# Slot one-hot sums of the dense blocks: two scaled fp16 weight parts in place of three bf16 parts, with a new PSUM layout, a ScalarE/VectorE evacuation and a range guard

A Trainium2 kernel in Tile, reviewed for correctness before it was run.

## The reference

~~~python
import numpy as np
import jax
import jax.numpy as jnp
def _softmax(x, axis=-1):
    return jax.nn.softmax(x, axis=axis)
def _gelu(x):
    return jax.nn.gelu(x, approximate=True)
def _silu(x):
    return jax.nn.silu(x)
def _sigmoid(x):
    return jax.nn.sigmoid(x)
def _layernorm(x, axis=-1, eps=1e-05):
    m = jnp.mean(x, axis=axis, keepdims=True)
    v = jnp.var(x, axis=axis, keepdims=True)
    return (x - m) / jnp.sqrt(v + eps)
def _scatter_add(tgt, idx, src, axis=0):
    return tgt.at[idx].add(src)
def _segment_sum(src, seg, n):
    return jax.ops.segment_sum(src, seg, n)
kernel_name = 'mk_gnn_preln_d1_gnn_r16_d8cdef'
def setup_inputs(seed: int=0):
    np.random.seed(seed)
    _w = jnp.asarray
    def _rec_inputs():
        import jax
        import jax.numpy as jnp
        _gk = jax.random.key(seed)
        x = -0.0002117 + 1 * jax.random.normal(jax.random.fold_in(_gk, 1), (625, 512), jnp.float32)
        _s = jax.random.randint(jax.random.fold_in(_gk, 2), (10000,), 0, 625, jnp.int32)
        _d = jax.random.randint(jax.random.fold_in(_gk, 3), (10000,), 0, 625, jnp.int32)
        _loop = jnp.arange(625, dtype=jnp.int32)
        src = jnp.concatenate([_s, _d, _loop])
        dst = jnp.concatenate([_d, _s, _loop])
        _o = jnp.argsort(dst, stable=True)
        src = src[_o]
        dst = dst[_o]
        edge_type_4 = jax.random.randint(jax.random.fold_in(_gk, 12), (20625,), 0, 4, jnp.int32)
        edge_weight = jax.random.uniform(jax.random.fold_in(_gk, 13), (20625,), jnp.float32, 0.0, 0.999995)
        return (x, src, dst, edge_type_4, edge_weight)
    x, src, dst, edge_type_4, edge_weight = _rec_inputs()
    def _L0_gnn_setup():
        import jax, jax.numpy as jnp
        import numpy as np
        DIM = 512
        NUM_REL = 4
        N_NODES = 3125
        N_EDGES = 10000
        def _layer_norm(x, g, b, eps=1e-05):
            mu = jnp.mean(x, axis=-1, keepdims=True)
            var = jnp.mean((x - mu) ** 2, axis=-1, keepdims=True)
            return (x - mu) * jax.lax.rsqrt(var + eps) * g + b
        key = jax.random.key(seed)
        ks = jax.random.split(key, 16)
        s = 1.0 / np.sqrt(DIM)
        inp = {'x': jax.random.normal(ks[0], (N_NODES, DIM), jnp.float32), 'edge_index': jax.random.randint(ks[1], (2, N_EDGES), 0, N_NODES, jnp.int32), 'edge_type': jax.random.randint(ks[2], (N_EDGES,), 0, NUM_REL, jnp.int32), 'edge_weight': jax.random.uniform(ks[3], (N_EDGES,), jnp.float32), 'W_self': jax.random.uniform(ks[4], (DIM, DIM), jnp.float32, -s, s), 'b_self': jnp.zeros((DIM,), jnp.float32), 'W_rel': jax.random.uniform(ks[5], (NUM_REL, DIM, DIM), jnp.float32, -s, s), 'b_rel': jnp.zeros((NUM_REL, DIM), jnp.float32), 'ln1_g': jnp.ones((DIM,), jnp.float32), 'ln1_b': jnp.zeros((DIM,), jnp.float32), 'ln2_g': jnp.ones((DIM,), jnp.float32), 'ln2_b': jnp.zeros((DIM,), jnp.float32), 'W_ffn1': jax.random.uniform(ks[6], (DIM, 2 * DIM), jnp.float32, -s, s), 'b_ffn1': jnp.zeros((2 * DIM,), jnp.float32), 'W_ffn2': jax.random.uniform(ks[7], (2 * DIM, DIM), jnp.float32, -1.0 / np.sqrt(2 * DIM), 1.0 / np.sqrt(2 * DIM)), 'b_ffn2': jnp.zeros((DIM,), jnp.float32)}
        return inp
    _L0_gnn_all = _L0_gnn_setup()
    _L0_gnn_in = {k: v for k, v in _L0_gnn_all.items() if k in ('W_self', 'b_self', 'W_rel', 'b_rel', 'ln1_g', 'ln1_b', 'ln2_g', 'ln2_b', 'W_ffn1', 'b_ffn1', 'W_ffn2', 'b_ffn2')}
    del _L0_gnn_all
    return {'x': x, 'src': src, 'dst': dst, 'edge_type_4': edge_type_4, 'edge_weight': edge_weight, 'L0_gnn_W_self': _L0_gnn_in['W_self'], 'L0_gnn_b_self': _L0_gnn_in['b_self'], 'L0_gnn_W_rel': _L0_gnn_in['W_rel'], 'L0_gnn_b_rel': _L0_gnn_in['b_rel'], 'L0_gnn_ln1_g': _L0_gnn_in['ln1_g'], 'L0_gnn_ln1_b': _L0_gnn_in['ln1_b'], 'L0_gnn_ln2_g': _L0_gnn_in['ln2_g'], 'L0_gnn_ln2_b': _L0_gnn_in['ln2_b'], 'L0_gnn_W_ffn1': _L0_gnn_in['W_ffn1'], 'L0_gnn_b_ffn1': _L0_gnn_in['b_ffn1'], 'L0_gnn_W_ffn2': _L0_gnn_in['W_ffn2'], 'L0_gnn_b_ffn2': _L0_gnn_in['b_ffn2']}
def reference(x, src, dst, edge_type_4, edge_weight, L0_gnn_W_self, L0_gnn_b_self, L0_gnn_W_rel, L0_gnn_b_rel, L0_gnn_ln1_g, L0_gnn_ln1_b, L0_gnn_ln2_g, L0_gnn_ln2_b, L0_gnn_W_ffn1, L0_gnn_b_ffn1, L0_gnn_W_ffn2, L0_gnn_b_ffn2):
    import jax
    import jax.numpy as jnp
    def _L0_gnn_ref(x, edge_index, edge_type, edge_weight, W_self, b_self, W_rel, b_rel, ln1_g, ln1_b, ln2_g, ln2_b, W_ffn1, b_ffn1, W_ffn2, b_ffn2):
        import jax, jax.numpy as jnp
        import numpy as np
        DIM = 512
        NUM_REL = 4
        N_NODES = 3125
        N_EDGES = 10000
        def _layer_norm(x, g, b, eps=1e-05):
            mu = jnp.mean(x, axis=-1, keepdims=True)
            var = jnp.mean((x - mu) ** 2, axis=-1, keepdims=True)
            return (x - mu) * jax.lax.rsqrt(var + eps) * g + b
        n = x.shape[0]
        src, dst = (edge_index[0], edge_index[1])
        xs = x[src]
        total_msg = jnp.zeros_like(xs)
        for r in range(NUM_REL):
            w_r = jnp.where(edge_type == r, edge_weight, 0.0)
            total_msg = total_msg + (xs @ W_rel[r] + b_rel[r]) * w_r[:, None]
        agg = jax.ops.segment_sum(total_msg, dst, num_segments=n)
        deg = jax.ops.segment_sum(edge_weight, dst, num_segments=n)
        agg = agg / jnp.maximum(deg, 1.0)[:, None]
        h = x @ W_self + b_self + agg
        x1 = _layer_norm(x + h, ln1_g, ln1_b)
        ffn = jax.nn.gelu(x1 @ W_ffn1 + b_ffn1, approximate=False) @ W_ffn2 + b_ffn2
        out = _layer_norm(x1 + ffn, ln2_g, ln2_b)
        return out
    edge_index = jnp.stack([src, dst])
    h = jnp.maximum(_layernorm(x, axis=-1), 0.0)
    x = x + _L0_gnn_ref(h, edge_index, edge_type_4, edge_weight, L0_gnn_W_self, L0_gnn_b_self, L0_gnn_W_rel, L0_gnn_b_rel, L0_gnn_ln1_g, L0_gnn_ln1_b, L0_gnn_ln2_g, L0_gnn_ln2_b, L0_gnn_W_ffn1, L0_gnn_b_ffn1, L0_gnn_W_ffn2, L0_gnn_b_ffn2)
    return x
_drawn_inputs = setup_inputs
def setup_inputs(seed=0):
    import zlib
    import numpy as np
    out = dict(_drawn_inputs(seed))
    spreads = {'L0_gnn_b_self': (0.0, 0.1),
     'L0_gnn_b_rel': (0.0, 0.1),
     'L0_gnn_ln1_g': (1.0, 0.2),
     'L0_gnn_ln1_b': (0.0, 0.1),
     'L0_gnn_ln2_g': (1.0, 0.2),
     'L0_gnn_ln2_b': (0.0, 0.1),
     'L0_gnn_b_ffn1': (0.0, 0.417),
     'L0_gnn_b_ffn2': (0.0, 0.1)}
    factors = {}
    for name, (base, spread) in spreads.items():
        noise = np.random.default_rng([zlib.crc32(name.encode()), seed]).standard_normal(out[name].shape)
        drawn = base * np.exp(spread * noise) if base else spread * noise
        out[name] = jnp.asarray(drawn.astype(out[name].dtype))
    for name, factor in factors.items():
        out[name] = (out[name] * factor).astype(out[name].dtype)
    return out
~~~

## The kernel before

This version passed the check below.

Parts that the change does not touch are left out, as marked.

~~~python
from contextlib import ExitStack
import math
import concourse.bass as bass
import concourse.tile as tile
from concourse import mybir
from concourse.masks import make_identity
from concourse._compat import with_exitstack
F32 = mybir.dt.float32
F32R = mybir.dt.float32r
I32 = mybir.dt.int32
BF16 = mybir.dt.bfloat16
AF = mybir.ActivationFunctionType
ALU = mybir.AluOpType
P = 128
EG = 6
TILES = 6
SLOTS = 64
class EdgePlan:
    def __init__(self, n_nodes, nb):
        self.dense = tuple(range(nb - 2))
        self.inner = [b for b in range(nb) if b not in self.dense]
        self.each = -(-n_nodes // nb)
        assert self.each < P
        self.first = [b * self.each for b in range(nb)]
        self.size = [min(self.each, n_nodes - n) for n in self.first]
class Plan:
    class Op:
        pass
    def __init__(self, buffers, free=None, behind=1.0):
        self.buffers, self.ops, self.free, self.behind = dict(buffers), [], dict(free or {}), behind
    def op(self, engine, us, fn, after=(), take=(), give=(), lag=0.08, rank=None, order=False, level=None, at=0.0, shared=False):
        o = Plan.Op()
        o.engine, o.us, o.fn, o.take, o.give, o.lag, o.rank, o.level = engine, us, fn, list(take), list(give), lag, rank, level
        o.least, o.shared = at, shared
        if engine == "PE":
            o.lag = max(lag, self.behind)
        o.after = [(a, a.us if order and a.engine == engine else a.us + (0.0 if a.engine == engine == "PE" else a.lag))
                   for a in after if a is not None]
        o.n, o.at, o.nexts = len(self.ops), None, []
        for a, _ in o.after:
            a.nexts.append(o)
# ... lines 42 to 89 left out
def gnn_layer(ctx, tc, x, edges, edge_groups, firsts, fourths, windows, w_self, w_rel, w_ffn1, w_ffn2, brel_in, rows_in, cols_in, out, n_edges):
    nc = tc.nc
    N, D = out.shape
    R = w_rel.shape[0]
    F = w_ffn1.shape[1]
    NT = edges.shape[2]
    NB = -(-N // P)
    NP = NB * P
    KD = D // P
    KF = F // P
    EPS = 1e-5
    BASE = 4095
    DOWN = (1.0 - 2.0 ** -13) / BASE
    UP = float(BASE + 1)
    ep = EdgePlan(N, NB)
    NG = ep.each
    NC = R * NB
    OUTER = ep.dense
    inner = ep.inner
    B0 = inner[0]
    ND = len(OUTER)
    INNER = len(inner)
    SL = windows.shape[1] // 4
    GROUPS = INNER * TILES
    ROOM = TILES * P
    PE, DVE, ACT, POOL, SP = (getattr(mybir.EngineType, n) for n in ("PE", "DVE", "Activation", "Pool", "SP"))
    const = ctx.enter_context(tc.tile_pool(name="const", bufs=1))
    work = ctx.enter_context(tc.tile_pool(name="work", bufs=4))
    dram = ctx.enter_context(tc.tile_pool(name="dram", bufs=1, space=bass.MemoryType.DRAM))
    ps = ctx.enter_context(tc.tile_pool(name="ps", bufs=8, space=bass.MemoryType.PSUM))
    ROWS = 51
    def row(name, dtype=F32, shape=(P, D)):
        return const.tile(list(shape), dtype, tag="row", name=name, bufs=ROWS)
    def bank(name, shape=(P, D), dtype=F32):
        return ps.tile(list(shape), dtype, tag="ps", name=name)
    class Carved:
        def __init__(self, tag, words):
            self.tile, self.n = const.tile([P, words], F32, tag=tag, name=f"{tag}_first"), 0
        def take(self, *dims, dtype=F32):
            n = -(-math.prod(dims) * (2 if dtype == BF16 else 4) // 4)
            assert self.n + n <= self.tile.shape[1]
            ap = self.tile[:, self.n:self.n + n]
            self.n += n
            if dtype != F32:
                ap = ap.bitcast(dtype)
            names = "abcde"[:len(dims)]
            if len(dims) == 1:
                return ap
            return ap.rearrange(f"p ({' '.join(names)}) -> p {' '.join(names)}", **dict(zip(names[1:], dims[1:])))
    early, late, hot = Carved("w1", KD * F), Carved("rows", 4 * D), Carved("w2", KF * D)
    xs = const.tile([P, NB, D], F32, tag="xs", name="xs")
    brel = const.tile([P, D], F32, name="brel")
    brel_4 = const.tile([P, D], F32R, name="brel_4")
    cols = const.tile([P, KF + 2 * KD], F32, name="cols")
    bf1, g1_T, b1_T = cols[:, :KF], cols[:, KF:KF + KD], cols[:, KF + KD:]
    bself_bc, bf2_bc = row("bself"), row("bf2")
    first_of_tile = early.take(NT, dtype=I32)
    def load_x(to, b0, b1, queue=nc.sync):
        queue.dma_start(to[:, b0:b1, :], bass.AP(tensor=x.tensor, offset=x.offset + b0 * NG * D,
                                                   ap=[[D, P], [NG * D, b1 - b0], [1, D]]))
    def load_rows(to, i0, i1):
        nc.sync.dma_start(to, bass.AP(tensor=rows_in.tensor, offset=rows_in.offset + i0 * D,
                                      ap=[[0, P], [1, (i1 - i0) * D]]))
    raw = {}
# ... lines 154 to 164 left out
    load_x(xs, 3, NB)
    any_ = nc.const_aps.tensor(1.0, [P, D], BF16)
    ident = const.tile([P, P], F32, name="ident")
    make_identity(nc, ident)
    ones = const.tile([P, 1], F32, name="ones")
    nc.vector.memset(ones, 1.0)
    half = const.tile([P, 1], F32, name="half")
    nc.vector.memset(half, -0.5)
    eps = const.tile([P, 1], F32, name="eps")
    nc.vector.memset(eps, EPS)
    gelu_of = const.tile([P, 1], F32, name="gelu_of")
    valid = const.tile([P, 1], F32, name="valid")
    n_groups = const.tile([P, INNER, 3], F32, name="n_groups")
    counts = const.tile([P, 2, INNER], BF16, name="counts")
    pads = const.tile([P, INNER], BF16, name="pads")
    ends_g = const.tile([P, 2, INNER], F32, name="ends_g")
    at_g = const.tile([P, GROUPS], F32, name="at_g")
    first_g = const.tile([P, GROUPS], I32, name="first_g")
    step_g = const.tile([P, TILES], F32, name="step_g")
    groups = const.tile([P, GROUPS, 4, EG], I32, name="groups")
    group_f = const.tile([P, GROUPS, 3, EG], F32, name="group_f")
    row_g = const.tile([P, GROUPS, EG], I32, name="row_g")
    wide_g = const.tile([P, GROUPS, EG], F32, name="wide_g")
    up_to = const.tile([P, P], BF16, name="up_to")
    all_of = const.tile([P, P], BF16, name="all_of")
    numbers = early.take(ROOM)
    past = early.take(INNER, ROOM, dtype=BF16)
    wgt_g = const.tile([P, GROUPS, EG - 1], F32, name="wgt_g")
    node_row = const.tile([P, NP], F32, name="node_row")
    TB = 8
    TP = 2
    HB = NC * 2
    UNIT = SL // 4
    QT = 4
    node_f = const.tile([P, NB], F32, name="node_f")
    ident_b = const.tile([P, P], BF16, name="ident_b")
    grid = const.tile([P, NG, TB], BF16, name="grid")
    keys = const.tile([P, HB, TP], BF16, name="keys")
    lows = [hot.take(UNIT // TB, P, TB, dtype=BF16) for _ in range(2)]
    highs = [hot.take(UNIT // TP, 3 * HB, TP, dtype=BF16) for _ in range(2)]
    eqs = const.tile([P, UNIT // TP, HB, TP], BF16, name="eqs")
    def node_constants():
        place = work.tile([P, 1], F32, tag="place", name="place", bufs=1)
        nc.gpsimd.iota(place, pattern=[[0, 1]], base=0, channel_multiplier=1, allow_small_or_imprecise_dtypes=True)
        nc.gpsimd.memset(node_f, 2.0 * N)
        for b in range(NB):
            n = ep.size[b]
            nc.vector.tensor_scalar(node_f[:n, b:b + 1], place[:n], float(ep.first[b]), None, op0=ALU.add)
    def hot_constants():
        nc.gpsimd.iota(keys, pattern=[[1, HB], [0, TP]], base=0, channel_multiplier=0,
                       allow_small_or_imprecise_dtypes=True)
        for t in lows:
            nc.gpsimd.memset(t[:, :, NG:NG + 1, :], 1.0)
            nc.gpsimd.memset(t[:, :, NG + 1:, :], 0.0)
        nc.gpsimd.iota(grid, pattern=[[1, NG], [0, TB]], base=0, channel_multiplier=0,
                       allow_small_or_imprecise_dtypes=True)
    def row_constants():
        nc.gpsimd.iota(node_row, pattern=[[1, NP]], base=0, channel_multiplier=0,
                       allow_small_or_imprecise_dtypes=True)
        nc.gpsimd.iota(numbers, pattern=[[1, ROOM]], base=0, channel_multiplier=0,
                       allow_small_or_imprecise_dtypes=True)
        nc.gpsimd.iota(step_g, pattern=[[EG * P, TILES]], base=0, channel_multiplier=EG,
                       allow_small_or_imprecise_dtypes=True)
        nc.gpsimd.memset(all_of, 1.0)
        nc.gpsimd.memset(up_to, 1.0)
        nc.gpsimd.affine_select(up_to, up_to, pattern=[[1, P]], base=0, channel_multiplier=-1,
                                compare_op=ALU.is_ge, fill=0.0)
    def aggregate(st, name):
        n = st.shape[0]
        t = work.tile([P, 4], F32, tag="mv", name=f"mv_{name}", bufs=6)
# ... lines 235 to 252 left out
    z_first = const.tile([P, NB, D], F32, tag="z", name="z_first")
    z = Late(lambda: const.tile([P, NB, D], F32, tag="z", name="z"))
    rx = const.tile([P, NB, 2], F32, name="rx")
    def turned_tile(b, name, dtype=F32):
        if b < NB - 1:
            return const.tile([P, KD, 2 * P], dtype, tag="T", name=f"{name}_{b}", bufs=NB // 2)
        return const.tile([P, KD, P], dtype, tag="T1", name=f"{name}_{b}")
# ... lines 260 to 262 left out
    table = dram.tile([R * NP, D], F32, name="table")
    kept = {}
    def bias_rows():
        n = (P - NG) * D
        nc.sync.dma_start(bass.AP(tensor=table.tensor, offset=table.offset + NG * D, ap=[[NP * D, R], [P * D, NB], [1, n]]),
                          bass.AP(tensor=brel_in.tensor, offset=brel_in.offset, ap=[[n, R], [0, NB], [1, n]]))
    def new_rows(c):
        kept[c] = row(f"m_{c}")
        nc.sync.dma_start(kept[c][NG:NG + 1, :], brel_in[c // NB:c // NB + 1, :D])
    def store_rows(c):
        row0, n = c * P, NG // 16 * 16
        nc.sync.dma_start(table[row0:row0 + n, :], kept[c][:n])
        nc.sync.dma_start(table[row0 + n:row0 + NG, :], kept[c][n:NG])
    n_out = const.tile([1, 1], I32, name="n_out")
    NEAR = 1.5 * 2.0 ** 23
    def blocks_of(out, of):
        nc.vector.tensor_scalar(out, of, 1.0 / NG, 0.5 / NG - 0.5, op0=ALU.mult, op1=ALU.add)
        nc.vector.tensor_scalar(out, out, NEAR, None, op0=ALU.add)
        nc.vector.tensor_scalar(out, out, -NEAR, None, op0=ALU.add)
    cnt = const.tile([P, 1], F32, name="cnt")
    def count_outside():
        nc.vector.tensor_scalar(n_groups[:, :, 2], ends_g[:, 0, :], float(ROOM), None, op0=ALU.is_gt)
        nc.vector.reduce_sum(cnt, n_groups[:, :, 2], axis=mybir.AxisListType.X)
        nc.vector.tensor_sub(cnt, cnt, valid)
    def total_outside():
        pcnt = bank("pcnt")
        nc.tensor.matmul(pcnt[0:1, 0:1], cnt, ones, start=True, stop=True)
        nc.vector.tensor_scalar(n_out, pcnt[0:1, 0:1], float(n_edges), None, op0=ALU.add)
    N4 = fourths.shape[1]
    rdeg = const.tile([P, NB], F32, name="rdeg")
    found = early.take(ND, NT)
    before = const.tile([P, 4, NB], F32, name="before")
    at_i = const.tile([P, 2, NB], I32, name="at_i")
    at_f = const.tile([P, 2, NB], F32, name="at_f")
    ends = early.take(NB, max(SL, N4))
    ends_1 = early.take(NT)
    dst_4 = early.take(NB, N4, dtype=I32)
    win = late.take(NB, 4, SL, dtype=I32)
    def before_node(out, of, n, a, e):
        nc.vector.tensor_tensor(found[:, :e - a, :n], of, node_f[:, a:e].unsqueeze(2).to_broadcast([P, e - a, n]), op=ALU.is_lt)
        nc.vector.reduce_sum(out[:, a:e], found[:, :e - a, :n], axis=mybir.AxisListType.X)
    def rows_of(table_, at, to, a, e):
        for b in range(a, e):
            nc.gpsimd.indirect_dma_start(out=to(b), out_offset=None, in_=table_[:, :],
                                         in_offset=bass.IndirectOffsetOnAxis(ap=at[:, b:b + 1], axis=0))
    def find_tiles(a, e):
        if a == 0:
            nc.vector.tensor_copy(ends_1, first_of_tile)
        before_node(before[:, 0, :], ends_1.unsqueeze(1).to_broadcast([P, e - a, NT]), NT, a, e)
        nc.vector.tensor_scalar(at_f[:, 0, a:e], before[:, 0, a:e], -1.0, 0.0, op0=ALU.add, op1=ALU.max)
        nc.vector.tensor_copy(at_i[:, 0, a:e], at_f[:, 0, a:e])
    def rows_of_tiles(a, e):
        rows_of(fourths, at_i[:, 0, :], lambda b: dst_4[:, b, :], a, e)
    def find_windows(a, e):
        nc.vector.tensor_copy(ends[:, a:e, :N4], dst_4[:, a:e])
        before_node(before[:, 1, :], ends[:, a:e, :N4], N4, a, e)
        nc.vector.scalar_tensor_tensor(before[:, 1, a:e], at_f[:, 0, a:e], float(N4), before[:, 1, a:e],
                                       op0=ALU.mult, op1=ALU.add)
        nc.vector.tensor_scalar(at_f[:, 1, a:e], before[:, 1, a:e], -1.0, 0.0, op0=ALU.add, op1=ALU.max)
        nc.vector.tensor_copy(at_i[:, 1, a:e], at_f[:, 1, a:e])
    def rows_of_windows(a, e):
        rows_of(windows, at_i[:, 1, :], lambda b: win[:, b, :, :].rearrange("p f s -> p (f s)"), a, e)
    slot_w = early.take(NB, SL)
    ends_w = ends[:, :, :SL]
    slot_f = early.take(4, ND, SL)
    fields = const.tile([P, ND, 5, 2, SL], BF16, name="fields")
    turned_fields = {}
    def slot_weights(a, e):
        n = e - a
        on = found[:, :n, :SL]
        nc.vector.tensor_copy(ends_w[:, a:e], win[:, a:e, 1, :])
        nc.vector.tensor_tensor(on, ends_w[:, a:e], node_f[:, a:e].unsqueeze(2).to_broadcast([P, n, SL]), op=ALU.is_equal)
        nc.vector.tensor_mul(slot_w[:, a:e], on, win[:, a:e, 3, :].bitcast(F32))
        nc.vector.reduce_sum(before[:, 3, a:e], on, axis=mybir.AxisListType.X)
    def slot_degrees():
        nc.vector.reduce_sum(rdeg, slot_w, axis=mybir.AxisListType.X)
        nc.vector.reduce_sum(valid, before[:, 3, :], axis=mybir.AxisListType.X)
        nc.vector.tensor_scalar(rdeg, rdeg, 1.0, None, op0=ALU.max)
        nc.vector.reciprocal(rdeg, rdeg)
    def both(t):
        return t.unsqueeze(2).to_broadcast([P, ND, 2, SL])
    def slot_fields():
        src_, typ_, block, low = (slot_f[:, q] for q in range(4))
        rest = found[:, :ND, :SL]
        nc.vector.tensor_copy(src_, win[:, :ND, 0, :])
        nc.vector.tensor_copy(typ_, win[:, :ND, 2, :])
        blocks_of(block, src_)
        nc.vector.scalar_tensor_tensor(low, block, -float(NG), src_, op0=ALU.mult, op1=ALU.add)
        nc.vector.tensor_copy(fields[:, :, 0], both(low))
        nc.vector.scalar_tensor_tensor(fields[:, :, 1, 0], typ_, float(NB), block, op0=ALU.mult, op1=ALU.add)
        nc.vector.tensor_scalar(fields[:, :, 1, 1], fields[:, :, 1, 0], float(NC), None, op0=ALU.add)
        w = slot_w[:, :ND]
        nc.vector.tensor_copy(fields[:, :, 2], both(w))
        nc.vector.tensor_sub(rest, w, fields[:, :, 2, 0])
        nc.vector.tensor_copy(fields[:, :, 3], both(rest))
        nc.vector.tensor_sub(fields[:, :, 4], both(rest), fields[:, :, 3])
    deg_T = const.tile([P, INNER, P], F32R, name="deg_T")
    deg_4 = const.tile([P, INNER, 4, P // 4], F32, name="deg_4")
    def cleared():
        nc.vector.memset(deg_4, 0.0)
        nc.vector.memset(brel, 0.0)
    Q = P // 4
    HALF = slice(2 * Q, P)
# ... lines 366 to 370 left out
    deg = const.tile([P, INNER, R], F32, name="deg")
    def relation_degrees():
        typ_ = found[:, :INNER, :SL]
        of = slot_f.rearrange("p q b s -> p (q b s)")[:, :INNER * R * SL].rearrange("p (b r s) -> p b r s", b=INNER, r=R)
        nc.vector.tensor_copy(typ_, win[:, ND:, 2, :])
        for r in range(R):
            nc.vector.scalar_tensor_tensor(of[:, :, r, :], typ_, float(r), slot_w[:, ND:], op0=ALU.is_equal, op1=ALU.mult)
        nc.vector.reduce_sum(deg, of, axis=mybir.AxisListType.X)
        nc.vector.tensor_copy(deg_4[:, :, :, :R], deg.unsqueeze(2).to_broadcast([P, INNER, 4, R]))
    def turn_degrees(box):
        p = box["p"] = bank("deg_t")
        for n in range(INNER):
            nc.tensor.transpose(p[:, n * P:(n + 1) * P], deg_4[:, n].rearrange("p q r -> p (q r)"), ident)
    def high_degrees(box):
        box["p"] = box["p"][:, :INNER * P].rearrange("r (n p) -> r n p", p=P)
        nc.scalar.copy(deg_T, box["p"])
    def low_degrees(box):
        for q in (1, 3):
# ... lines 389 to 406 left out
    def groups_past(box):
        nc.vector.tensor_copy(ends_g.rearrange("p a n -> p (a n)"), box["p"][:, :2 * INNER])
        for n in range(INNER):
            nc.vector.tensor_scalar(past[:, n, :], numbers, ends_g[:, 0, n:n + 1], None, op0=ALU.is_ge)
    def sum_pads(box):
        p = box["q"] = bank("pads")
        for k in range(GROUPS):
            n, t = divmod(k, TILES)
            nc.tensor.matmul(p[:, k:k + 1], past[:, n, t * P:(t + 1) * P], pads[:, n:n + 1], start=True, stop=True)
    def first_of_groups(box):
        for n in range(INNER):
            at = slice(n * TILES, (n + 1) * TILES)
            nc.vector.scalar_tensor_tensor(at_g[:, at], box["q"][:, at], ends_g[:, 1, n:n + 1], step_g, op0=ALU.add, op1=ALU.add)
        nc.vector.tensor_scalar(first_g, at_g, float(n_edges), None, op0=ALU.min)
    def load_groups(k0, k1):
        for k in range(k0, k1):
            nc.gpsimd.indirect_dma_start(
                out=groups[:, k].rearrange("p f q -> p (f q)"), out_offset=None, in_=edge_groups[:, :],
                in_offset=bass.IndirectOffsetOnAxis(ap=first_g[:, k:k + 1], axis=0))
    def group_columns():
        nc.vector.tensor_copy(group_f, groups[:, :, 0:3, :])
        src_, dst_, typ_ = (group_f[:, :, f, :] for f in range(3))
        row_ = wide_g
        blocks_of(row_, src_)
        nc.vector.scalar_tensor_tensor(row_, row_, float(P - NG), src_, op0=ALU.mult, op1=ALU.add)
        nc.vector.scalar_tensor_tensor(row_g, typ_, float(NP), row_, op0=ALU.mult, op1=ALU.add)
        nc.vector.tensor_tensor(wgt_g, dst_[:, :, 1:], dst_[:, :, 0:1].to_broadcast([P, GROUPS, EG - 1]), op=ALU.is_equal)
        nc.vector.tensor_mul(wgt_g, wgt_g, groups[:, :, 3, 1:].bitcast(F32))
    sums_w = {}
    def turn_fields(d, box):
        p = box["p"] = bank(f"tf_{d}", (P, 5, P), BF16)
        for f in range(5):
            nc.tensor.transpose(p[:, f, :], fields[:, d, f].rearrange("p h s -> p (h s)"), ident_b)
    def copy_fields(d, box):
        t = turned_fields[d] = const.tile([P, 5 * SL], BF16, tag="turned", name=f"turned_{d}", bufs=3)
        keys_, parts = t[:, :2 * SL].rearrange("p (f s) -> p f s", f=2), t[:, 2 * SL:].rearrange("p (a f t) -> p a f t", f=3, t=TP)
        for h in range(2):
            at = slice(h * SL, (h + 1) * SL)
            nc.scalar.copy(keys_[at], box["p"][at, 0:2, h::2])
            nc.scalar.copy(parts[at].rearrange("p a f t -> p f a t"), box["p"][at, 2:5, h::2].rearrange("p f (a t) -> p f a t", t=TP))
    def slot_hots(d, u):
        nb_, np_ = UNIT // TB, UNIT // TP
        of = turned_fields[d][:, :2 * SL].rearrange("p (f s) -> p f s", f=2)[:, :, u * UNIT:(u + 1) * UNIT]
        parts = turned_fields[d][:, 2 * SL + 3 * u * UNIT:2 * SL + 3 * (u + 1) * UNIT].rearrange("p (b t) -> p b t", t=TP)
        low, high = lows[(4 * d + u) % 2], highs[(4 * d + u) % 2]
        def pairs(f):
            return of[:, f].rearrange("p (a t) -> p a t", t=TP).unsqueeze(2).to_broadcast([P, np_, HB, TP])
        nc.vector.tensor_tensor(low[:, :, :NG, :],
                                of[:, 0].rearrange("p (a t) -> p a t", t=TB).unsqueeze(2).to_broadcast([P, nb_, NG, TB]),
                                grid.unsqueeze(1).to_broadcast([P, nb_, NG, TB]), op=ALU.is_equal)
        nc.vector.tensor_tensor(eqs, pairs(1), keys.unsqueeze(1).to_broadcast([P, np_, HB, TP]), op=ALU.is_equal)
        nc.vector.tensor_mul(high.rearrange("p a (f b) t -> p a f b t", f=3),
                             eqs.unsqueeze(2).to_broadcast([P, np_, 3, HB, TP]),
                             parts.rearrange("p (a f) t -> p a f t", f=3).unsqueeze(3).to_broadcast([P, np_, 3, HB, TP]))
        return low, high
    def slot_sums(d, u, q, low, high):
        if u == q == 0:
            sums_w[OUTER[d]] = const.tile([P, NC, P], F32, tag="sums_w" if d < 2 else "xs", name=f"sums_w{d}",
                                          bufs=2 if d < 2 else 1)
        p = bank(f"bank_{d}_{u}_{q}")
        W = 3 * HB
        for i in range(QT):
            t = q * QT + i
            nc.tensor.matmul(p[:, i * W:(i + 1) * W], low[:, t // TB, :, t % TB], high[:, t // TP, :, t % TP],
                             start=True, stop=True)
        return p
    def empty_sums(d, u, q, p):
        n0 = 2 * (u * UNIT + q * QT)
        nc.vector.tensor_reduce(
            sums_w[OUTER[d]][:NG + 1, :, n0:n0 + 2 * QT].rearrange("p c (t h) -> p t h c", h=2),
            p[:NG + 1, :QT * 3 * HB].rearrange("p (t a h c) -> p t h c a", t=QT, a=3, h=2),
            axis=mybir.AxisListType.X, op=ALU.add)
    PARTS = ()
    ORDER = (0, 1, 2, 3, R)
    MS = 10
    WARM = 8
    GATHER = 1.25
    LAND = 2.5
    SLACK = 1.2
    LAST_HOTS = (8, 14, 20, 26)
    LATER = 0.3
    G = 3
    PER_SUM = NC * P // D
    W2_FROM, W2_STEP = 30, 2.5
    ROOT_LATE, TURN_LATE = 1.0, 1.0
    X_AT = [3.2, 5.1, 8.0, 9.7, 9.7]
    W_AT = [4.6, 5.6, 6.4, 7.2]
    FIRSTS_AT = 6.0
    SECONDS_AT = 8.0
    units = [(d, u) for d in range(ND) for u in range(SL // UNIT)]
    together = [[b, b + 1] for b in range(0, NB - 1, 2)] + [[NB - 1]]
    plan = Plan(dict(ps=8, add=3, acc=1, one=2, oh=3, low=2, raw=6, row=ROWS - 6, ms=MS, es=6, ow=4, gT=8), free=dict(SP=4.2, Q=9.7), behind=0.6)
    op = plan.op
    ROW_Q, ADD_Q = 0.72, 1.45
# ... lines 501 to 516 left out
    def x_stats(i):
        parts = 2 if i == 0 else 1
        st = work.tile([P, parts, 6], F32, tag="bn", name=f"st_x{i}", bufs=4)
# ... lines 520 to 522 left out
        mv_x[i] = const.tile([P, 4], F32, name=f"mv_x{i}")
# ... lines 524 to 559 left out
    made = {}
    for a, e in ((0, ND), (ND, NB)):
        n, q = e - a, 0.3 if a == 0 else 0.9
        s = op("DVE", 0.5 + 0.48 * n, lambda a=a, e=e: find_tiles(a, e), after=[consts], rank=(q if a == 0 else 0.35, 0), at=FIRSTS_AT if a == 0 else SECONDS_AT)
# ... lines 564 to 566 left out
        made[a] = op("DVE", 1.2, lambda a=a, e=e: slot_weights(a, e), after=[s], rank=(q, 2))
    ib = op("DVE", 0.2, lambda: nc.vector.tensor_copy(ident_b, ident), rank=(0.25, 0), at=12.0)
    fields_made = op("DVE", 4.5, slot_fields, after=[made[0]], rank=(0.3, 3))
    degrees = op("DVE", 1.0, slot_degrees, after=[made[ND], made[0]], rank=(1.0, 1))
    box = {}
    g_ = op("DVE", 1.25, count_groups, after=[made[ND], made[0]], rank=(1.0, 0))
    g_ = op("PE", 0.2, lambda box=box: sum_groups(box), after=[g_, node_rows], take=["ps"], rank=(1.5, 0))
    g_ = ended = op("DVE", 1.35, lambda box=box: groups_past(box), after=[g_], give=["ps"], rank=(1.0, 0.1))
    g_ = padded = op("PE", 0.4, lambda box=box: sum_pads(box), after=[g_], take=["ps"], rank=(1.5, 0))
    g_ = op("DVE", 0.6, lambda box=box: first_of_groups(box), after=[g_], give=["ps"], rank=(1.0, 0.2))
    g_ = [move("POOL", 4.2, 0.6, lambda k=k: load_groups(k, k + 3), after=[g_], rank=(2.0, k), lag=2.4) for k in range(0, GROUPS, 3)]
    groups_made = op("DVE", 1.9, group_columns, after=g_, rank=(1.0, 3))
    by_relation = op("DVE", 2.0, relation_degrees, after=[made[ND], fields_made], rank=(1.0, 2))
    box = {}
    t = op("PE", 0.15, lambda box=box: turn_degrees(box), after=[by_relation], take=["ps"], rank=(1.5, 0))
    t = op("ACT", 0.4, lambda box=box: high_degrees(box), after=[t], rank=(1.5, 0))
    degrees_turned = op("DVE", 0.86, lambda box=box: low_degrees(box), after=[t], give=["ps"], rank=(1.0, 2))
    counted = op("DVE", 0.5, count_outside, after=[ended, degrees], rank=(1.0, 6))
    searched = [fields_made, by_relation, padded, counted, degrees]
    w_at, x_high, x_low, x_between, x_split = {}, {}, {}, {}, {}
    w_high, w_low, w_between, spare = {}, {}, {}, {}
    WHOLE = (0, 1)
    PLACES = {(2, "h"): lambda k: ("xs_2h", "xs", (NB, D), 1, k),
              (3, "h"): lambda k: (f"t_3h{k // 2}", "T", (2, D), NB // 2, k % 2), (3, "l"): lambda k: ("w1_l", "w1", (2 * KD, D), 1, k),
              (R, "l"): lambda k: ("w1_l", "w1", (2 * KD, D), 1, KD + k), (3, "d"): lambda k: ("z_3d", "z", (NB, D), 1, k)}
    def high_x(i):
        x_high[i] = row(f"hh_{i}", F32R, (P, KD, P))
        nc.scalar.activation(x_high[i], hT[i], AF.Copy, scale=DOWN)
    def unit_x(i):
        x_low[i] = row(f"hl_{i}", F32R, (P, KD, P))
        nc.scalar.activation(x_low[i], x_high[i].bitcast(F32), AF.Copy, scale=UP)
    def between_x(i):
        x_between[i] = row(f"hd_{i}", F32R, (P, KD, P))
        nc.vector.tensor_sub(x_between[i], x_low[i].bitcast(F32), hT[i])
    def low_x(i):
        nc.vector.scalar_tensor_tensor(x_low[i], hT[i], UP / BASE, x_low[i].bitcast(F32), op0=ALU.mult, op1=ALU.subtract)
    def place_w(r, k, part):
        place = PLACES.get((r, part))
        if place is None:
            return row(f"w{part}_{r}_{k}", F32R)
        name, tag, shape, bufs, at = place(k)
        if name not in spare:
            spare[name] = const.tile([P, *shape], F32R, tag=tag, name=name, bufs=bufs)
# ... lines 610 to 643 left out
    for n, r in enumerate(ORDER):
# ... lines 645 to 663 left out
        for i in range(NB):
            box, m = {}, None
            last = i == NB - 1
            for k0, k1 in ((0, 2), (2, 4)) if (r, i) != (0, 0) else [(k, k + 1) for k in range(KD)]:
                needs = [w_at[r, k] for k in range(k0, k1)]
                needs += [turned_h[j] for j in turned_h if j[0] == i and (i or j[1] <= k1)] if r in WHOLE else [x_split[i]]
                m = op("PE", (0.862 if r in WHOLE else 0.70) * (k1 - k0), lambda i=i, r=r, k0=k0, k1=k1, box=box: product(i, r, k0, k1, box),
                       after=[m, *needs], take=["ps"] if k0 == 0 else [],
                       give=released * (k1 - k0) if last else [], rank=(2 if r != R else 2.5, n, i, k0), lag=0.3)
            used[r, i] = m
# ... lines 674 to 685 left out
    turned_f = []
    for d in range(ND):
        box = {}
        t = op("PE", 0.3, lambda d=d, box=box: turn_fields(d, box), after=[fields_made, ib], take=["ps"], rank=(1, d))
        turned_f.append(op("ACT", 0.6, lambda d=d, box=box: copy_fields(d, box), after=[t], give=["ps"], rank=(0.9, d)))
    summed, h = {}, None
    for i, (d, u) in enumerate(units):
        box = {}
        needs = [used[2, NB - 1]] if d == 2 else []
        h = op("DVE", 2.7, lambda d=d, u=u, box=box: box.update(hots=slot_hots(d, u)),
               after=[h, turned_f[d], hot_consts], take=["low"], rank=(1.9, i) if d < 2 else (2, LAST_HOTS[u]), lag=0.4)
        for q in range(UNIT // QT):
            mm = op("PE", 0.26, lambda d=d, u=u, q=q, box=box: box.update({q: slot_sums(d, u, q, *box["hots"])}),
                    after=[h, *needs], take=["ps"], give=["low"] if q == UNIT // QT - 1 else [], lag=0.25, rank=(1.8, i, q))
            summed[d] = op("DVE", 0.57, lambda d=d, u=u, q=q, box=box: empty_sums(d, u, q, box[q]), after=[mm], give=["ps"],
                           rank=(0.7, i, q))
    hots_done = mm
    w1_sb, w2_sb, rows = [], [], []
    def load_w1(k):
        if not w1_sb:
            w1_sb.append(const.tile([P, KD, F], F32, tag="w1", name="w1_sb"))
# ... lines 707 to 711 left out
    def place_2(n):
        if n >= 2 * PER_SUM:
            return row(f"w2d_{n}", F32R)
        if n // PER_SUM == len(spare_2):
            spare_2.append(const.tile([P, PER_SUM, D], F32R, tag="sums_w", name=f"w2_digits{n // PER_SUM}", bufs=2))
        return spare_2[n // PER_SUM][:, n % PER_SUM]
    def high_w2(k):
        high_2[k] = place_2(k)
        nc.scalar.activation(high_2[k], raw_2[k], AF.Copy, scale=DOWN * UP)
    def between_w2(k):
        between_2[k] = place_2(KF + k)
        nc.vector.tensor_sub(between_2[k], raw_2[k], high_2[k].bitcast(F32))
    def low_w2(k):
        if not w2_sb:
            w2_sb.append(const.tile([P, KF, D], F32R, tag="w2", name="w2_low"))
        low_2[k] = w2_sb[0][:, k]
        nc.vector.scalar_tensor_tensor(low_2[k], high_2[k].bitcast(F32), -BASE / UP, raw_2[k], op0=ALU.mult, op1=ALU.add)
    def load_late_rows():
        rows.append(const.tile([P, 4, D], F32, tag="rows", name="late_rows"))
# ... lines 731 to 748 left out
    def first_row(j, ms, box):
        box["sum"] = bank(f"ea_{j}")
        nc.scalar.activation(box["sum"], ms[j], AF.Copy,
                             scale=groups[:, j // EG, 3, 0:1].bitcast(F32))
    def high(j, box):
        box["high"] = row(f"eh_{j}", F32R)
        nc.scalar.copy(box["high"], box["sum"])
    def low(j, box):
        box["low"] = row(f"el_{j}", F32R)
        nc.vector.tensor_sub(box["low"], box["sum"], box["high"].bitcast(F32))
    def parted(bs, k, units):
        return bs != (NB - 1,) or k + 1 < len(units)
    def row_added(j, ms, box, parts):
        k, q = divmod(j, EG)
        to = box["sum"]
# ... lines 764 to 789 left out
    BY_ACT = range(NB - 1)
    def add_to(b, of, rows_):
        sum_of[b] = of() if b == NB - 1 else z[:, b, :]
        total = None
        if b in BY_ACT:
            ow["t", b] = work.tile([P, 4], F32, tag="mv_a", name=f"mv_a{b}", bufs=len(BY_ACT))
# ... lines 796 to 801 left out
    H = P // 2
# ... lines 803 to 805 left out
    for bs, units_ in of_sum.items():
# ... lines 807 to 840 left out
        for q, b in enumerate(bs):
# ... lines 842 to 844 left out
            adds[b].append(m)
    def chunk_sum(b, c, first, last):
        if first:
            acc[b,] = bank(f"acc{b}")
# ... lines 849 to 864 left out
    def load_x_again():
        x_late["x"] = const.tile([P, NB, D], F32, tag="xs", name="x_late")
# ... lines 867 to 890 left out
    def block_stats(b):
        st = work.tile([P, 1, 6], F32, tag="bn", name=f"st_z{b}", bufs=4)
# ... lines 893 to 898 left out
    def turn_x1(b, box):
        box["p"] = turn(ow["x1", b], f"x1_{b}")
    def copy_x1(to, at, p):
        n = at.stop - at.start
        for k in range(KD):
# ... lines 904 to 943 left out
    class Forward:
        def __init__(self, name, x1T_of, sizes, split=True):
            self.name, self.x1T, self.at, n, self.split = name, x1T_of, [], 0, split
            for s in sizes:
# ... lines 948 to 989 left out
    class Second:
        def __init__(self, name, n, zi, xi, cuts, scale=float(BASE)):
            self.name, self.n, self.zi, self.xi, self.p, self.scale = name, n, zi, xi, {}, scale
            self.cuts = [slice(*c) for c in zip(cuts, cuts[1:])]
# ... lines 994 to 996 left out
        def summed(self, h):
            n, c = self.n, self.cuts[h]
            if h == 0:
                self.y = bank(f"y_{self.name}") if len(self.cuts) > 1 else row(f"y_{self.name}")
                self.st = work.tile([P, len(self.cuts), 6], F32, tag="bn2", name=f"st_y{self.name}", bufs=4)
# ... lines 1002 to 1071 left out
    with tc.If(at_["outside"] > 0):
        dg = const.tile([P, NB], F32, name="dg_all")
        all_ = const.tile([P, NB, D], F32, tag="xs", name="all_edges").rearrange("p b d -> p (b d)")[:, :10 * NT]
# ... lines 1075 to 1085 left out
        with tc.For_i(0, NT, 1) as j:
            gi = const.tile([P, 1], I32, name="gi")
            nc.vector.tensor_copy(gi, row_i[:, bass.ds(j, 1)])
            gw = const.tile([P, 2], F32, name="gw")
# ... lines 1090 to 1094 left out
            gt = const.tile([P, 1], I32, name="gt")
# ... lines 1096 to 1103 left out
            go = const.tile([P, NP], F32, tag="T", name="go", bufs=NB // 2)
# ... lines 1105 to 1119 left out
        w2_sb.append(const.tile([P, KF, D], F32, tag="w2", name="w2_again"))
# ... lines 1121 to 1123 left out
        with tc.For_i(0, NB, 1) as b:
            xb = row("xb")
            nc.sync.dma_start(xb, x[bass.ds(b * NG, P), :])
            st = work.tile([P, 1, 6], F32, tag="bn", name="st_again", bufs=4)
# ... lines 1128 to 1133 left out
            hT_b = const.tile([P, KD, P], F32, tag="T1", name="hT_again")
# ... lines 1135 to 1139 left out
            rd = work.tile([P, 1], F32, tag="rd", name="rd")
# ... lines 1141 to 1144 left out
            st = work.tile([P, 1, 6], F32, tag="bn", name="st_z_again", bufs=4)
# ... lines 1146 to 1150 left out
            x1T_b = const.tile([P, KD, 2 * P], F32, tag="T", name="x1T_again", bufs=NB // 2)
# ... lines 1152 to 1168 left out
_WS = ["L0_gnn_W_self", "L0_gnn_W_rel", "L0_gnn_W_ffn1", "L0_gnn_W_ffn2"]
_ROWS = ["L0_gnn_ln1_g", "L0_gnn_ln1_b", "L0_gnn_ln2_g", "L0_gnn_ln2_b", "L0_gnn_b_ffn2", "L0_gnn_b_self"]
_COLS = ["L0_gnn_b_ffn1", "L0_gnn_ln1_g", "L0_gnn_ln1_b"]
_OUTS = [((625, 512), "float32")]
def kernel(**inputs):
# ... lines 1174 to 1204 left out
    for name, v in [("x", x), ("edges", edges), ("edge_groups", edge_groups), ("firsts", firsts), ("fourths", fourths),
                    ("windows", windows), *((k, a[k]) for k in _WS), ("brel", brel), ("rows", rows), ("cols", cols)]:
        arrays[f"in_{name}_dram"] = v
        args.append(nc.dram_tensor(f"in_{name}_dram", v.shape, mybir.dt.from_np(v.dtype), kind="ExternalInput").ap())
    for i, (shape, dtype) in enumerate(_OUTS):
        dt = mybir.dt.from_np(_np.dtype(dtype))
        args.append(nc.dram_tensor(f"out_{i}_dram", shape, dt, kind="ExternalOutput").ap())
# ... lines 1212 to 1216 left out
~~~

## The change

The dense blocks turn edge slots into one-hot operands and sum the edge weights on the TensorEngine. The change splits each weight into two fp16 parts, the lower one scaled by `DEEP`, instead of three bf16 parts, so the one-hot products, the matmuls and the PSUM traffic shrink by a third. Matmuls are grouped six, five and five per bank. ScalarE writes the scaled-back low part and VectorE adds the high part, where a three-way reduction on VectorE stood before. Weights too large for fp16 are clamped and counted, so that the general fallback path takes over.

~~~diff
--- before.py
+++ after.py
@@ -8,8 +8,9 @@
 F32 = mybir.dt.float32
 F32R = mybir.dt.float32r
 I32 = mybir.dt.int32
 BF16 = mybir.dt.bfloat16
+F16 = mybir.dt.float16
 AF = mybir.ActivationFunctionType
 ALU = mybir.AluOpType
 P = 128
 EG = 6
@@ -125,9 +126,9 @@
     class Carved:
         def __init__(self, tag, words):
             self.tile, self.n = const.tile([P, words], F32, tag=tag, name=f"{tag}_first"), 0
         def take(self, *dims, dtype=F32):
-            n = -(-math.prod(dims) * (2 if dtype == BF16 else 4) // 4)
+            n = -(-math.prod(dims) * (2 if dtype in (BF16, F16) else 4) // 4)
             assert self.n + n <= self.tile.shape[1]
             ap = self.tile[:, self.n:self.n + n]
             self.n += n
             if dtype != F32:
@@ -190,20 +191,23 @@
     numbers = early.take(ROOM)
     past = early.take(INNER, ROOM, dtype=BF16)
     wgt_g = const.tile([P, GROUPS, EG - 1], F32, name="wgt_g")
     node_row = const.tile([P, NP], F32, name="node_row")
-    TB = 8
+    TB = 2
     TP = 2
     HB = NC * 2
     UNIT = SL // 4
-    QT = 4
+    CUTS = (0, 6, 11, 16)
+    PARTS_W = 2
+    DEEP = 2.0 ** 11
+    MOST = 2.0 ** 15
     node_f = const.tile([P, NB], F32, name="node_f")
-    ident_b = const.tile([P, P], BF16, name="ident_b")
-    grid = const.tile([P, NG, TB], BF16, name="grid")
-    keys = const.tile([P, HB, TP], BF16, name="keys")
-    lows = [hot.take(UNIT // TB, P, TB, dtype=BF16) for _ in range(2)]
-    highs = [hot.take(UNIT // TP, 3 * HB, TP, dtype=BF16) for _ in range(2)]
-    eqs = const.tile([P, UNIT // TP, HB, TP], BF16, name="eqs")
+    ident_b = const.tile([P, P], F16, name="ident_b")
+    grid = const.tile([P, NG, TB], F16, name="grid")
+    keys = const.tile([P, HB, TP], F16, name="keys")
+    lows = [hot.take(UNIT // TB, P, TB, dtype=F16) for _ in range(2)]
+    highs = [hot.take(UNIT // TP, PARTS_W * HB, TP, dtype=F16) for _ in range(2)]
+    eqs = const.tile([P, UNIT // TP, HB, TP], F16, name="eqs")
     def node_constants():
         place = work.tile([P, 1], F32, tag="place", name="place", bufs=1)
         nc.gpsimd.iota(place, pattern=[[0, 1]], base=0, channel_multiplier=1, allow_small_or_imprecise_dtypes=True)
         nc.gpsimd.memset(node_f, 2.0 * N)
@@ -281,9 +285,11 @@
         nc.vector.tensor_scalar(out, out, -NEAR, None, op0=ALU.add)
     cnt = const.tile([P, 1], F32, name="cnt")
     def count_outside():
         nc.vector.tensor_scalar(n_groups[:, :, 2], ends_g[:, 0, :], float(ROOM), None, op0=ALU.is_gt)
-        nc.vector.reduce_sum(cnt, n_groups[:, :, 2], axis=mybir.AxisListType.X)
+        nc.vector.tensor_scalar(cnt, cnt, 1.0, None, op0=ALU.is_gt)
+        for n in range(INNER):
+            nc.vector.tensor_add(cnt, cnt, n_groups[:, n, 2:3])
         nc.vector.tensor_sub(cnt, cnt, valid)
     def total_outside():
         pcnt = bank("pcnt")
         nc.tensor.matmul(pcnt[0:1, 0:1], cnt, ones, start=True, stop=True)
@@ -324,9 +330,9 @@
         rows_of(windows, at_i[:, 1, :], lambda b: win[:, b, :, :].rearrange("p f s -> p (f s)"), a, e)
     slot_w = early.take(NB, SL)
     ends_w = ends[:, :, :SL]
     slot_f = early.take(4, ND, SL)
-    fields = const.tile([P, ND, 5, 2, SL], BF16, name="fields")
+    fields = const.tile([P, ND, 2 + PARTS_W, 2, SL], F16, name="fields")
     turned_fields = {}
     def slot_weights(a, e):
         n = e - a
         on = found[:, :n, :SL]
@@ -350,13 +356,14 @@
         nc.vector.scalar_tensor_tensor(low, block, -float(NG), src_, op0=ALU.mult, op1=ALU.add)
         nc.vector.tensor_copy(fields[:, :, 0], both(low))
         nc.vector.scalar_tensor_tensor(fields[:, :, 1, 0], typ_, float(NB), block, op0=ALU.mult, op1=ALU.add)
         nc.vector.tensor_scalar(fields[:, :, 1, 1], fields[:, :, 1, 0], float(NC), None, op0=ALU.add)
-        w = slot_w[:, :ND]
-        nc.vector.tensor_copy(fields[:, :, 2], both(w))
-        nc.vector.tensor_sub(rest, w, fields[:, :, 2, 0])
-        nc.vector.tensor_copy(fields[:, :, 3], both(rest))
-        nc.vector.tensor_sub(fields[:, :, 4], both(rest), fields[:, :, 3])
+        w, near = slot_w[:, :ND], src_
+        nc.vector.tensor_scalar(near, w, MOST, -MOST, op0=ALU.min, op1=ALU.max)
+        nc.vector.tensor_copy(fields[:, :, 2], both(near))
+        nc.vector.tensor_sub(rest, near, fields[:, :, 2, 0])
+        nc.vector.tensor_scalar(fields[:, :, 3], both(rest), DEEP, None, op0=ALU.mult)
+        nc.vector.scalar_tensor_tensor(rest, w, MOST ** -2, w, op0=ALU.mult, op1=ALU.mult, accum_out=cnt)
     deg_T = const.tile([P, INNER, P], F32R, name="deg_T")
     deg_4 = const.tile([P, INNER, 4, P // 4], F32, name="deg_4")
     def cleared():
         nc.vector.memset(deg_4, 0.0)
@@ -433,50 +440,52 @@
         nc.vector.tensor_tensor(wgt_g, dst_[:, :, 1:], dst_[:, :, 0:1].to_broadcast([P, GROUPS, EG - 1]), op=ALU.is_equal)
         nc.vector.tensor_mul(wgt_g, wgt_g, groups[:, :, 3, 1:].bitcast(F32))
     sums_w = {}
     def turn_fields(d, box):
-        p = box["p"] = bank(f"tf_{d}", (P, 5, P), BF16)
-        for f in range(5):
+        p = box["p"] = bank(f"tf_{d}", (P, 2 + PARTS_W, P), F16)
+        for f in range(2 + PARTS_W):
             nc.tensor.transpose(p[:, f, :], fields[:, d, f].rearrange("p h s -> p (h s)"), ident_b)
     def copy_fields(d, box):
-        t = turned_fields[d] = const.tile([P, 5 * SL], BF16, tag="turned", name=f"turned_{d}", bufs=3)
-        keys_, parts = t[:, :2 * SL].rearrange("p (f s) -> p f s", f=2), t[:, 2 * SL:].rearrange("p (a f t) -> p a f t", f=3, t=TP)
+        t = turned_fields[d] = const.tile([P, (2 + PARTS_W) * SL], F16, tag="turned", name=f"turned_{d}", bufs=3)
+        keys_, parts = t[:, :2 * SL].rearrange("p (f s) -> p f s", f=2), t[:, 2 * SL:].rearrange("p (a f t) -> p a f t", f=PARTS_W, t=TP)
         for h in range(2):
             at = slice(h * SL, (h + 1) * SL)
             nc.scalar.copy(keys_[at], box["p"][at, 0:2, h::2])
-            nc.scalar.copy(parts[at].rearrange("p a f t -> p f a t"), box["p"][at, 2:5, h::2].rearrange("p f (a t) -> p f a t", t=TP))
+            nc.scalar.copy(parts[at].rearrange("p a f t -> p f a t"), box["p"][at, 2:2 + PARTS_W, h::2].rearrange("p f (a t) -> p f a t", t=TP))
     def slot_hots(d, u):
         nb_, np_ = UNIT // TB, UNIT // TP
         of = turned_fields[d][:, :2 * SL].rearrange("p (f s) -> p f s", f=2)[:, :, u * UNIT:(u + 1) * UNIT]
-        parts = turned_fields[d][:, 2 * SL + 3 * u * UNIT:2 * SL + 3 * (u + 1) * UNIT].rearrange("p (b t) -> p b t", t=TP)
+        parts = turned_fields[d][:, 2 * SL + PARTS_W * u * UNIT:2 * SL + PARTS_W * (u + 1) * UNIT].rearrange("p (b t) -> p b t", t=TP)
         low, high = lows[(4 * d + u) % 2], highs[(4 * d + u) % 2]
         def pairs(f):
             return of[:, f].rearrange("p (a t) -> p a t", t=TP).unsqueeze(2).to_broadcast([P, np_, HB, TP])
         nc.vector.tensor_tensor(low[:, :, :NG, :],
                                 of[:, 0].rearrange("p (a t) -> p a t", t=TB).unsqueeze(2).to_broadcast([P, nb_, NG, TB]),
                                 grid.unsqueeze(1).to_broadcast([P, nb_, NG, TB]), op=ALU.is_equal)
         nc.vector.tensor_tensor(eqs, pairs(1), keys.unsqueeze(1).to_broadcast([P, np_, HB, TP]), op=ALU.is_equal)
-        nc.vector.tensor_mul(high.rearrange("p a (f b) t -> p a f b t", f=3),
-                             eqs.unsqueeze(2).to_broadcast([P, np_, 3, HB, TP]),
-                             parts.rearrange("p (a f) t -> p a f t", f=3).unsqueeze(3).to_broadcast([P, np_, 3, HB, TP]))
+        nc.vector.tensor_mul(high.rearrange("p a (f b) t -> p a f b t", f=PARTS_W),
+                             eqs.unsqueeze(2).to_broadcast([P, np_, PARTS_W, HB, TP]),
+                             parts.rearrange("p (a f) t -> p a f t", f=PARTS_W).unsqueeze(3).to_broadcast([P, np_, PARTS_W, HB, TP]))
         return low, high
     def slot_sums(d, u, q, low, high):
         if u == q == 0:
             sums_w[OUTER[d]] = const.tile([P, NC, P], F32, tag="sums_w" if d < 2 else "xs", name=f"sums_w{d}",
                                           bufs=2 if d < 2 else 1)
         p = bank(f"bank_{d}_{u}_{q}")
-        W = 3 * HB
-        for i in range(QT):
-            t = q * QT + i
-            nc.tensor.matmul(p[:, i * W:(i + 1) * W], low[:, t // TB, :, t % TB], high[:, t // TP, :, t % TP],
+        n = CUTS[q + 1] - CUTS[q]
+        to = p[:, :n * PARTS_W * HB].rearrange("p (a t b) -> p t a b", a=PARTS_W, t=n)
+        for i, t in enumerate(range(CUTS[q], CUTS[q + 1])):
+            nc.tensor.matmul(to[:, i], low[:, t // TB, :, t % TB], high[:, t // TP, :, t % TP].rearrange("p (a b) -> p a b", a=PARTS_W),
                              start=True, stop=True)
         return p
-    def empty_sums(d, u, q, p):
-        n0 = 2 * (u * UNIT + q * QT)
-        nc.vector.tensor_reduce(
-            sums_w[OUTER[d]][:NG + 1, :, n0:n0 + 2 * QT].rearrange("p c (t h) -> p t h c", h=2),
-            p[:NG + 1, :QT * 3 * HB].rearrange("p (t a h c) -> p t h c a", t=QT, a=3, h=2),
-            axis=mybir.AxisListType.X, op=ALU.add)
+    def empty_sums(d, u, q, p, low_part):
+        n, n0 = CUTS[q + 1] - CUTS[q], 2 * (u * UNIT + CUTS[q])
+        to = sums_w[OUTER[d]][:NG + 1, :, n0:n0 + 2 * n]
+        first, rest = (p[:NG + 1, a * n * HB:(a + 1) * n * HB].rearrange("p (m c) -> p c m", c=NC) for a in range(PARTS_W))
+        if low_part:
+            nc.scalar.activation(to, rest, AF.Copy, scale=1.0 / DEEP)
+        else:
+            nc.vector.tensor_add(to, to, first)
     PARTS = ()
     ORDER = (0, 1, 2, 3, R)
     MS = 10
     WARM = 8
@@ -580,9 +589,9 @@
     box = {}
     t = op("PE", 0.15, lambda box=box: turn_degrees(box), after=[by_relation], take=["ps"], rank=(1.5, 0))
     t = op("ACT", 0.4, lambda box=box: high_degrees(box), after=[t], rank=(1.5, 0))
     degrees_turned = op("DVE", 0.86, lambda box=box: low_degrees(box), after=[t], give=["ps"], rank=(1.0, 2))
-    counted = op("DVE", 0.5, count_outside, after=[ended, degrees], rank=(1.0, 6))
+    counted = op("DVE", 0.5, count_outside, after=[ended, degrees, fields_made], rank=(1.0, 6))
     searched = [fields_made, by_relation, padded, counted, degrees]
     w_at, x_high, x_low, x_between, x_split = {}, {}, {}, {}, {}
     w_high, w_low, w_between, spare = {}, {}, {}, {}
     WHOLE = (0, 1)
@@ -691,14 +700,16 @@
     summed, h = {}, None
     for i, (d, u) in enumerate(units):
         box = {}
         needs = [used[2, NB - 1]] if d == 2 else []
-        h = op("DVE", 2.7, lambda d=d, u=u, box=box: box.update(hots=slot_hots(d, u)),
+        h = op("DVE", 2.42, lambda d=d, u=u, box=box: box.update(hots=slot_hots(d, u)),
                after=[h, turned_f[d], hot_consts], take=["low"], rank=(1.9, i) if d < 2 else (2, LAST_HOTS[u]), lag=0.4)
-        for q in range(UNIT // QT):
-            mm = op("PE", 0.26, lambda d=d, u=u, q=q, box=box: box.update({q: slot_sums(d, u, q, *box["hots"])}),
-                    after=[h, *needs], take=["ps"], give=["low"] if q == UNIT // QT - 1 else [], lag=0.25, rank=(1.8, i, q))
-            summed[d] = op("DVE", 0.57, lambda d=d, u=u, q=q, box=box: empty_sums(d, u, q, box[q]), after=[mm], give=["ps"],
+        for q in range(len(CUTS) - 1):
+            mm = op("PE", 0.042 * (CUTS[q + 1] - CUTS[q]) + 0.01, lambda d=d, u=u, q=q, box=box: box.update({q: slot_sums(d, u, q, *box["hots"])}),
+                    after=[h, *needs], take=["ps"], give=["low"] if q == len(CUTS) - 2 else [], lag=0.25, rank=(1.8, i, q))
+            n = CUTS[q + 1] - CUTS[q]
+            low = op("ACT", 0.22 + 0.04 * n, lambda d=d, u=u, q=q, box=box: empty_sums(d, u, q, box[q], True), after=[mm], rank=(0.65, i, q))
+            summed[d] = op("DVE", 0.07 + 0.0417 * n, lambda d=d, u=u, q=q, box=box: empty_sums(d, u, q, box[q], False), after=[low], give=["ps"],
                            rank=(0.7, i, q))
     hots_done = mm
     w1_sb, w2_sb, rows = [], [], []
     def load_w1(k):
~~~

## The check

The check is the build for the chip, then a run in the instruction-level simulator with its race detector on. The run must end, and the outputs must be finite and agree with the reference within bounds. The ways it can end:

A. it passes
B. a data race: two accesses to the same memory (SBUF, PSUM or DRAM) that nothing orders, a PSUM bank conflict among them
C. a semaphore race: a wait that different increments can meet, or an increment or clear that is not ordered with a wait and can change what the wait sees
D. deadlock or hang: instructions wait on each other for ever, whether the build finds the cycle, the simulator stops, or the run times out
E. NaN or inf turns up in an output or on the way
F. wrong values: finite, but they differ from the reference by more than the check allows
G. a read of memory that was never written or still holds another tile's data, or an access out of bounds
H. the build refuses the kernel: no space, an operand or instruction that the hardware rules do not allow, or a check of the builder such as low-precision accumulation
I. the chip stops the program with an error

## The review, before the run

Sizes: N=625, NB=5, NG=125, ND=3, NC=20, HB=40, SL=64, UNIT=16.

**PSUM layout.** The largest cut is 6, so `n * PARTS_W * HB` = 480 fp32 columns, inside one 512-column bank. `to` is laid out `(a t b)`. Each matmul writes `[P, 2, 40]` with steps `n*40` and 1. Its moving operand is `high[...]` split as `(a b)`, the `(f b)` order in which `slot_hots` wrote it. `empty_sums` reads part `a` at `a*n*HB` as `(m c)`, with m = 2·t + h. The destination column is `2*(u*UNIT + CUTS[q])` + m. Node 2s+h is what `h::2` selected at index s in `copy_fields`, so the indices agree. The last columns are 118 to 127, inside the tile. Every read PSUM column has been written. All matmuls use `start=True, stop=True` on disjoint columns and nothing accumulates. The PSUM page says `first_mm` clears bits and not data, so repeating it in one bank is harmless.

**Evacuation order.** ScalarE writes `to` first and VectorE then does `tensor_add(to, to, first)`. The plan has `after=[low]`, and Tile sees the read after write on `to`. The two reads of the bank are therefore serialised, and `give=["ps"]` comes only with the VectorE op. The add has one PSUM input. `summed[d]` is still the last add of a block. Ready times and ranks grow together, so earlier cuts are emitted first.

**Operand buffers.** `lows` take 1024 words each and `highs` 640. The total is 3328 of the 4096 words in `hot`. `give=["low"]` moves to `q == len(CUTS) - 2`, the last of three cuts. `hots_done = mm` is still the last reader.

**Shapes.** With TB=2, `low` is `[P, 8, 128, 2]`, indexed by `t // TB` and `t % TB`. Its constant rows still come from `hot_constants`. The `parts` slice starts at 2·SL + 32u and holds 8×2×2 values, matching the `(a f t)` layout. The multiply keeps its previous rank and only f falls from 3 to 2. The transpose output and input are both F16, and the four fields fill 1 KiB of a bank.

**Numerics.** Keys to 39 and low indices to 124 are exact in fp16. The residual is at most about 2^-11·|w|, so scaling by 2048 cannot overflow. For weights below 1 the two parts carry about 22 bits or more. Sums are fp32 and 1/2048 is exact. Padding sources that overflow fp16 would matter, but the same kind of fields make gather rows in `group_columns`, which suggests that the padding is small.

**Range guard.** `near` reuses `src_` after its last read in `low`. `rest` is overwritten only after field 3 is made. `cnt` is written by `accum_out`, and `count_outside` gained `fields_made` in its `after`. For these weights the sum is at most 192·2^-30, so `is_gt 1.0` gives 0. The rest reproduces the old sum of the overflow flags minus `valid`, and the fallback is not taken.

**Names.** The loop variable `low` is rebound by `def low(j, box)` before the plan's callbacks can need it. The lambdas bind `d`, `u`, `q` and `box`. The visible uses of `QT` are gone.

**Slots.** The plan holds banks a little longer, but takes and gives remain balanced, and no new op needs a bank while holding one. The `xs` tile of d=2 is first written after `used[2, NB - 1]`. Total SBUF use falls.

**Least trust.** `scalar_tensor_tensor(..., accum_out=cnt)` deserves the least: no visible line uses that form elsewhere, so it rests on the builder accepting it. The VectorE page does describe an accumulator output as a main instruction plus an accumulator read that writes the result, so `cnt` needs no initial value. The strided two-dimensional matmul output comes next, and it is legal within one bank.

Chances: A 83%, B 2%, C 1%, D 3%, E 2%, F 3%, G 2%, H 4%, I 0%.

Forecast: A

## The result

The version passed the check. It also gave the right result on a Trainium2 chip.

## Which parts matter

Each of these was run through the same check:

- the change without its part at lines 285 to 358 (from `nc.vector.reduce_sum(cnt, n_groups[:, :, 2], axis=mybir.AxisListType.X`) of the kernel before: was refused by the build ("AssertionError: transpose output must match lhsT dtype out.dtype=float16 lhsT.dtype=bfloat16 /   line 1079, in gnn_layer: plan.emit() /   line 51, in emit: o.fn()")
- the change without its part at lines 437 to 446 (from `p = box["p"] = bank(f"tf_{d}", (P, 5, P), BF16)`) of the kernel before: was refused by the build ("AssertionError: transpose output must match lhsT dtype out.dtype=bfloat16 lhsT.dtype=float16 /   line 1082, in gnn_layer: plan.emit() /   line 51, in emit: o.fn()")

## Why

The version passed the check, and a chip run gave the right result. Two runs with a part left out show that the source tile and the PSUM tile of the transposes have to change dtype together.

**The fp16 chain.** `turn_fields` transposes `fields` into `bank(f"tf_{d}", (P, 2 + PARTS_W, P), F16)`, and `fields` is itself F16. Without the part at lines 285 to 358, `fields` stayed BF16 and the build refused: "out.dtype=float16 lhsT.dtype=bfloat16". Without the part at lines 437 to 446, the bank stayed BF16 and the build refused the opposite pair.

The carver had to learn the dtype too, with `dtype in (BF16, F16)`. Had F16 been counted as four bytes, the two `lows` alone would have taken 4096 words. That is all of `hot`, so the first `highs` would have failed the assert in `take` (not run).

**The PSUM layout.** The longest cut has six matmuls, so a bank uses 6·2·40 = 480 of its 512 fp32 columns. Seven would need 560 and would not fit (not run).

The matmul writes through `"p (a t b) -> p t a b"` and `empty_sums` reads part `a` from `a * n * HB`. The same `n` is taken from `CUTS` in both places. Within a part, the 40 columns are two halves of 20, so `(m c)` gives m = 2·t + h, which is the node order of `h::2` in `copy_fields`. A part start of `a * 6 * HB` in `empty_sums` alone would read the low part from the wrong columns in the five-matmul cuts (not run).

The matmuls write disjoint columns and nothing accumulates. The Trainium skill's page PSUM — Partial Sum Buffer says that `first_mm` clears bits and leaves the data, so repeating `start=True` in a bank loses nothing.

**Two engines empty one bank.** ScalarE writes `to` from `rest`, then VectorE runs `tensor_add(to, to, first)`. The plan puts the VectorE op behind with `after=[low]`, and Tile then sees a read after a write on `to`. Only the VectorE op has `give=["ps"]`, so a bank is not counted free after the first half. With the order of the two reversed, the add would read `to` before its write (not run).

**The range guard.** `cnt` is now written in `slot_fields` by `accum_out=cnt` and read in `count_outside`. The addition of `fields_made` to `counted`'s `after` keeps the plan from placing the reader first. Neither `ended` nor `degrees` depends on `fields_made`, so without it no `after` in the plan would hold the read behind the write (not run).

With weights below 1, the sum over ND·SL = 192 slots is below 192·2^-30. The comparison with 1.0 therefore gives 0 and the old count remains.

**The numbers.** A weight below 1 rounds to fp16 with a residual of at most 2^-12. Times `DEEP` that is at most 0.5, which fp16 holds with its own eleven bits. ScalarE takes the factor off with `scale=1.0 / DEEP`, which is exact. Without the scale back alone, the low part would enter the sums 2048 times too large; without `DEEP` alone, it would be 2048 times too small and all but lost (not run).

**What is not settled.** The inputs never exceed `MOST`, so the clamp changes no value and the new guard never sends the kernel to the fallback. The left-out-part runs test the agreement of dtypes and nothing of the layout, the evacuation order or the guard. The code that chooses the order of emission is partly left out. The padding values of `windows` are not shown either. The pass speaks for both only on these inputs.

## On a chip

A simulator pass alone would leave open fp16 behaviour and cross-engine timing on silicon; here the result states that a Trainium2 chip also gave the right output. That covers these inputs only, so a weight above `MOST` remains untried there, and the times written into the plan are estimates that nothing shown measures. This rests on the reported result and the code.

## The review in hindsight

The forecast was right. The deciding steps were the index check, where m = 2·t + h was traced back to `h::2`, and the check that "`count_outside` gained `fields_made` in its `after`". The line "The transpose output and input are both F16" is the very agreement that both runs with a part left out broke.

The review gave least trust to `accum_out=cnt`, and the builder accepted it. It also judged correctly that the strided two-dimensional matmul output is legal within one bank.

Two statements were weaker than they sound. "Ready times and ranks grow together, so earlier cuts are emitted first" leans on plan code that is largely left out, and `after=[h, *needs]` does not itself order the cuts. The remark on padding sources is an inference, marked as such with "suggests". The order does matter, since `slot_sums` creates the `sums_w` tile only at `u == q == 0` and the last cut gives `low` back. The pass fits both statements on these inputs without proving either.

## What to carry to other kernels

When a kernel changes the dtype of a transposed operand, follow it through the source tile, the PSUM tile and the identity together; two runs here were refused because one side stayed bf16. When an evacuation is split over two engines, check that the second op depends on the first and that only the last one frees the bank. When PSUM columns of one bank are regrouped, check that each matmul is its own group on columns that no other writes, that no accumulation is open in that bank, that the columns still fit the bank, and that the reader follows the new layout; by the skill's account a new start flag clears bits and not data.
